# A change to a kernel

A Trainium2 kernel in raw Bass. Each change is traced through the code before it is run; then its result is given, and at the end why.

## The inputs

From the reference program:

~~~python
kernel_name = 'mk_seq_preln_d1_jaxref_r4_3d0f44'
_drawn_inputs = setup_inputs
def setup_inputs(seed: int=0):
    np.random.seed(seed)
    _w = jnp.asarray
    def _L0_attn_setup():
        import jax, jax.numpy as jnp
        import numpy as np
        HIDDEN = 1024
        NUM_HEADS = 32
        HEAD_DIM = HIDDEN // NUM_HEADS
        def _fp8_roundtrip(x):
            return x.astype(jnp.float8_e4m3fn).astype(jnp.float32)
        key = jax.random.key(seed)
        ks = jax.random.split(key, 10)
        B, S = (2, 1024)
        hidden_states = jax.random.normal(ks[0], (B, S, HIDDEN), dtype=jnp.float32)
        scale = 0.02
        def lin(kw, kb):
            w = jax.random.normal(kw, (HIDDEN, HIDDEN), dtype=jnp.float32) * scale
            b = jax.random.normal(kb, (HIDDEN,), dtype=jnp.float32) * scale
            return (w, b)
        wq, bq = lin(ks[1], ks[2])
        wk, bk = lin(ks[3], ks[4])
        wv, bv = lin(ks[5], ks[6])
        wl, bl = lin(ks[7], ks[8])
        wq, bq = (_fp8_roundtrip(wq), _fp8_roundtrip(bq))
        wk, bk = (_fp8_roundtrip(wk), _fp8_roundtrip(bk))
        wv, bv = (_fp8_roundtrip(wv), _fp8_roundtrip(bv))
        return {'hidden_states': hidden_states, 'wq': wq, 'bq': bq, 'wk': wk, 'bk': bk, 'wv': wv, 'bv': bv, 'wl': wl, 'bl': bl}
    _L0_attn_in = _L0_attn_setup()
    def _L0_ffn_setup():
        import jax, jax.numpy as jnp
        import numpy as np
        B, S, D_IN, D_OUT = (2, 512, 1024, 1024)
        E, K, R = (8, 2, 16)
        SCALING = 32.0 / 16.0
        key = jax.random.key(seed)
        ks = jax.random.split(key, 6)
        x = jax.random.normal(ks[0], (B, S, D_IN), dtype=jnp.float32)
        gate_w = jax.random.normal(ks[1], (E, D_IN), dtype=jnp.float32) * 0.02
        base_w = jax.random.normal(ks[2], (D_OUT, D_IN), dtype=jnp.float32) * 0.02
        base_b = jax.random.normal(ks[3], (D_OUT,), dtype=jnp.float32) * 0.02
        lora_A = jax.random.normal(ks[4], (E, R, D_IN), dtype=jnp.float32) * 0.02
        lora_B = jax.random.normal(ks[5], (E, D_OUT, R), dtype=jnp.float32) * 0.02
        return {'x': x, 'gate_w': gate_w, 'base_w': base_w, 'base_b': base_b, 'lora_A': lora_A, 'lora_B': lora_B}
    _L0_ffn_in = _L0_ffn_setup()
    _d = {'L0_attn_hidden_states': _L0_attn_in['hidden_states'], 'L0_attn_wq': _L0_attn_in['wq'], 'L0_attn_bq': _L0_attn_in['bq'], 'L0_attn_wk': _L0_attn_in['wk'], 'L0_attn_bk': _L0_attn_in['bk'], 'L0_attn_wv': _L0_attn_in['wv'], 'L0_attn_bv': _L0_attn_in['bv'], 'L0_attn_wl': _L0_attn_in['wl'], 'L0_attn_bl': _L0_attn_in['bl'], 'L0_ffn_gate_w': _L0_ffn_in['gate_w'], 'L0_ffn_base_w': _L0_ffn_in['base_w'], 'L0_ffn_base_b': _L0_ffn_in['base_b'], 'L0_ffn_lora_A': _L0_ffn_in['lora_A'], 'L0_ffn_lora_B': _L0_ffn_in['lora_B']}
    _x0 = _d['L0_attn_hidden_states']
    _d['L0_attn_hidden_states'] = jax.random.normal(jax.random.fold_in(jax.random.key(seed), 1), (2, 2048, 1024), dtype=_x0.dtype)
    del _x0
    return _d
def setup_inputs(seed=0):
    import zlib
    import numpy as np
    out = dict(_drawn_inputs(seed))
    spreads = {}
    factors = {'L0_attn_bq': 31.796, 'L0_attn_bk': 25.72, 'L0_attn_bv': 8.0, 'L0_ffn_base_b': 3.589}
    for name, (base, spread) in spreads.items():
        noise = np.random.default_rng([zlib.crc32(name.encode()), seed]).standard_normal(out[name].shape)
        drawn = base * np.exp(spread * noise) if base else spread * noise
        out[name] = jnp.asarray(drawn.astype(out[name].dtype))
    for name, factor in factors.items():
        out[name] = (out[name] * factor).astype(out[name].dtype)
    return out
~~~

## The kernel

This version passes the check below. Parts that the changes do not touch are left out, as marked.

~~~python
from contextlib import ExitStack
import concourse.bass as bass
from concourse import mybir
P = 128
QD = 32
NQ = P // QD
HID = 1024
HEADS = 32
HD = HID // HEADS
assert HD == QD and HEADS == QD
KC = HID // P
HALF = 512
NB = HID // HALF
EXPERTS = 8
RANK = 16
ER = EXPERTS * RANK
AG = ER + EXPERTS
LORA_SCALING = 32.0 / 16.0
# ... lines 19 to 24 stand in the diff
AX = mybir.AxisListType
F32 = mybir.dt.float32
F16 = mybir.dt.float16
I32 = mybir.dt.int32
U32 = mybir.dt.uint32
RMAX = bass.bass_isa.ReduceOp.max
GROUPS = ("k", "q", "v", "base")
MATRICES = ("k", "ag", "q", "v", "base")
K_, AG_, Q_, V_, BASE_ = range(len(MATRICES))
def block_kernel(nc, x, wT, agT, lora_b, biases, out):
    T = x.shape[0] // P
    with ExitStack() as ctx:
        def sb(name, shape, dt=F32):
            return ctx.enter_context(nc.sbuf_tensor(name, shape, dt))
        def ps(name, shape, dt=F32):
            return ctx.enter_context(nc.psum_tensor(name, shape, dt))
        def sem(name):
            return ctx.enter_context(nc.semaphore(name))
        w_hi = {g: sb(f"w_hi_{g}", [P, KC, HID], F16) for g in ("k", "q")}
        w_lo = {g: sb(f"w_lo_{g}", [P, KC, HID], F16) for g in ("k", "q")}
        v_parts = sb("v_parts", [P, 2, KC, HID], F16)
        base_parts = sb("base_parts", [P, KC, 2, HID], F16)
        w_hi["v"], w_lo["v"] = v_parts[:, 0, :, :], v_parts[:, 1, :, :]
        w_hi["base"], w_lo["base"] = base_parts[:, :, 0, :], base_parts[:, :, 1, :]
        ag_hi = sb("ag_hi", [P, KC, AG], F16)
        ag_lo = sb("ag_lo", [P, KC, AG], F16)
        lora_up = sb("lora_up", [P, HID])
        bias = {g: sb(f"bias_{g}", [P, HID]) for g in GROUPS}
# ... lines 53 to 57 left out
        NG = len(MATRICES)
        w_chunk_sum = sb("w_chunk_sum", [P, NG, KC])
        w_part_max = sb("w_part_max", [P, NG])
        w_max = sb("w_max", [P, NG])
        w_clamped = sb("w_clamped", [P, NG])
        w_exp = sb("w_exp", [P, NG], I32)
        w_scale_bits = sb("w_scale_bits", [P, NG], I32)
# ... lines 65 to 91 stand in the diff
        base_slots = base_parts[:, :, :, :].rearrange("p k a n -> p (k a n)").bitcast(F32).rearrange(
            "p (k n) -> p k n", k=KC)
        HK = KC // 2
        staged = {"k": [stage[:, k, :] for k in range(KC)],
                  "ag": [ag_stage[:, k, :] for k in range(KC)],
                  "q": [q_stage[:, k, :] for k in range(KC)],
# ... lines 98 to 109 stand in the diff
        x2_lo = sb("x2_lo", [P, KC, P], F16)
        low = sb("low", [P, ER])
        low_t = sb("low_t", [P, P])
# ... lines 113 to 117 left out
        top = sb("top", [P, QD])
        den = sb("den", [P, QD])
        inv = sb("inv", [P, QD])
# ... lines 121 to 132 left out
        acc = [ps(f"acc{i}", [P, HALF]) for i in range(3)]
        turn_ps = ps("turn_ps", [P, HID])
        attn_ps = ps("attn_ps", [P, HID])
# ... lines 136 to 143 left out
        max_all = sem("max_all")
        scale_step = sem("scale_step")
        scale_ready = sem("scale_ready")
# ... lines 147 to 152 stand in the diff
        lo_reduced = sem("lo_reduced")
        flag_ready = sem("flag_ready")
        w_lo_done = sem("w_lo_done")
        diag_zero = sem("diag_zero")
# ... lines 157 to 159 left out
        y_stored = sem("y_stored")
# ... lines 161 to 168 left out
        k_acc = sem("k_acc")
        q_acc = sem("q_acc")
        v_acc = sem("v_acc")
        k_biased = sem("k_biased")
        q_biased = sem("q_biased")
        v_biased = sem("v_biased")
# ... lines 175 to 180 stand in the diff
        top_ready = sem("top_ready")
        shifted = sem("shifted")
        exped = sem("exped")
        den_ready = sem("den_ready")
        inv_ready = sem("inv_ready")
        prob_ready = sem("prob_ready")
        pt_ready = sem("pt_ready")
        ctx_acc = sem("ctx_acc")
        ctx_turned = sem("ctx_turned")
        x1_ready = sem("x1_ready")
# ... lines 191 to 196 left out
        x2t_done = sem("x2t_done")
        x2hi_ready = sem("x2hi_ready")
# ... lines 199 to 210 left out
        low_ready = sem("low_ready")
        low_turned = sem("low_turned")
        lowt_ready = sem("lowt_ready")
# ... lines 214 to 220 stand in the diff
            return ap[bass.ds(t * P, P), :]
        def pipeline(eng, step, tail):
            step(0, prev=False, nxt=True)
# ... lines 224 to 228 left out
        def _(sp):
            sp.dma_start(ld, rows(x, 0)).then_inc(ld_loaded, 16)
            def load(g):
                src = wT[GROUPS.index(g)]
                for k in order[g]:
                    if g == "v":
                        sp.wait_ge(w_lo_done, order["k"].index(k) + 1)
                    elif g == "base" and k >= HK:
                        sp.wait_ge(w_lo_done, V_ * KC + order["v"].index(k) + 1)
                    sp.dma_start(staged[g][k], src[k * P:(k + 1) * P, :]).then_inc(w_loaded[g][k], 16)
            load("k")
            sp.dma_start(ag_stage, agT.rearrange("(k p) n -> p k n", p=P)).then_inc(ag_loaded, 16)
            load("q")
            for b, g in enumerate(GROUPS):
                sp.dma_start(bias[g][:, :], biases[b:b + 1, :].to_broadcast([P, HID])).then_inc(const_loaded, 16)
# ... lines 244 to 247 left out
            load("base")
            sp.wait_ge(w_lo_done, n_split)
            sp.dma_start(res, rows(x, 0)).then_inc(res_loaded, 16)
            def store(p):
                sp.wait_ge(base_free, 2 * p + 4)
                sp.dma_start(rows(out, p), y).then_inc(y_stored, 16)
            def step(t, prev, nxt):
# ... lines 255 to 257 left out
                if prev:
                    sp.wait_ge(x1_ready, t)
                    sp.dma_start(res, rows(x, t)).then_inc(res_loaded, 16)
                    store(t - 1)
            pipeline(sp, step, lambda t: store(t - 1))
            sp.wait_ge(y_stored, 16 * (T + 1))
        @block.gpsimd
        def _(pool):
            def root(t, i, mv_ready, var_ready, root_ready, rstd_ready):
                pool.wait_ge(mv_ready, t + 1)
                nc.gpsimd.tensor_tensor(var[:, i:i + 1], mv[:, i, 1:2], eps[:, :], ALU.add).then_inc(var_ready, 1)
# ... lines 269 to 272 left out
                nc.gpsimd.tensor_tensor(rstd[:, i:i + 1], root_var[:, i:i + 1], x_scale[:, :],
                                        ALU.mult).then_inc(rstd_ready, 1)
            nc.gpsimd.memset(ident[:, :], 0.0).then_inc(ident_zero, 1)
            pool.wait_ge(ident_zero, 1)
            nc.gpsimd.affine_select(out=ident[:, :], in_=ident[:, :], compare_op=ALU.not_equal, fill=1.0, base=0,
                                    pattern=[[-1, P]], channel_multiplier=1).then_inc(consts_set, 1)
            for e in range(EXPERTS):
                nc.gpsimd.memset(expert_no[:, e:e + 1], float(e)).then_inc(consts_set, 1)
            nc.gpsimd.memset(eps[:, :], LN_EPS).then_inc(consts_set, 1)
            nc.gpsimd.memset(pow_half[:, :], -0.5).then_inc(consts_set, 1)
# ... lines 283 to 289 stand in the diff
                    pool.wait_ge(w_lo_done, BASE_ * KC)
                    nc.gpsimd.memset(diag, 0.0).then_inc(diag_zero, 1)
                    pool.drain()
                pool.wait_ge(max_part, j + 1)
                nc.gpsimd.partition_all_reduce(w_max[:, j:j + 1], w_part_max[:, j:j + 1], P, RMAX).then_inc(max_all, 1)
            pool.wait_ge(const_loaded, 16 * (len(GROUPS) + 1))
            def norm2(p):
                root(p, 1, mv2, var2, root2, rstd2)
# ... lines 298 to 330 stand in the diff
            pipeline(pool, step, tail)
        @block.scalar
        def _(act):
            magnitudes = [part[:, :, :].rearrange("p k n -> p (k n)") for part in (x2_hi, x2_lo)]
            def sums(g):
                j = MATRICES.index(g)
                for i, k in enumerate(order[g]):
                    if g == "ag":
                        act.wait_ge(ag_loaded, 16)
                    else:
                        act.wait_ge(w_loaded[g][k], 16)
                    n = j * KC + i
                    if n >= 2:
                        act.wait_ge(sum_chunk, n - 1)
                    nc.scalar.activation(magnitudes[n % 2][:, 0:staged[g][k].shape[-1]], staged[g][k], ACT.Abs,
                                         accum_out=w_chunk_sum[:, j, k:k + 1]).then_inc(sum_chunk, 1)
            def high_parts(g, hi):
                j = MATRICES.index(g)
                act.wait_ge(scale_ready, j + 1)
                for k in order[g][:ACT_HI]:
                    if g == "base" and k >= HK:
                        act.wait_ge(w_lo_done, BASE_ * KC + k - HK + 1)
                    nc.scalar.activation(hi[:, k, :], staged[g][k], ACT.Copy,
                                         scale=w_scale[:, j:j + 1]).then_inc(w_hi_act, 1)
            def rows_hi(t, dst, done, ready):
                for h in range(2):
                    act.wait_ge(done, 2 * t + h + 1)
                    c = KC // 2
                    nc.scalar.copy(dst[:, h * c:(h + 1) * c, :],
                                   turn_ps[:, h * HALF:(h + 1) * HALF].rearrange("p (k n) -> p k n", k=c)
# ... lines 361 to 374 stand in the diff
            def low_copy(p):
# ... lines 376 to 400 stand in the diff
                low_copy(t - 1)
            pipeline(act, step, tail)
        @block.vector
        def _(dve):
            nc.vector.memset(low[:, :], 0.0).then_inc(base_free, 2)
            nc.vector.memset(logits[:, :], 0.0).then_inc(y_stored, 16)
            def prepare(g, hi, lo):
                j = MATRICES.index(g)
                dve.wait_ge(sum_chunk, KC * (j + 1))
                nc.vector.tensor_reduce(w_part_max[:, j:j + 1], w_chunk_sum[:, j, :], AX.X,
                                        ALU.max).then_inc(max_part, 1)
                dve.wait_ge(max_all, j + 1)
                nc.vector.tensor_scalar(w_clamped[:, j:j + 1], w_max[:, j:j + 1], 2.0 ** -90, None,
                                        ALU.max).then_inc(scale_step, 1)
                dve.wait_ge(scale_step, 2 * j + 1)
                nc.vector.tensor_single_scalar(w_exp[:, j:j + 1], w_clamped[:, j:j + 1].bitcast(I32), 0x7F800000,
                                               ALU.bitwise_and).then_inc(scale_step, 1)
                dve.wait_ge(scale_step, 2 * j + 2)
                nc.vector.tensor_scalar(w_scale_bits[:, j:j + 1], w_exp[:, j:j + 1], -1.0,
                                        float((W_SCALE_EXP + 254) << 23), ALU.mult, ALU.add).then_inc(scale_ready, 1)
                nc.vector.tensor_scalar(w_undo_bits[:, j:j + 1], w_exp[:, j:j + 1],
                                        float((W_SCALE_EXP + X_SCALE_EXP) << 23), None, ALU.subtract
                                        ).then_inc(undo_ready, 1)
                dve.wait_ge(scale_ready, j + 1)
                if g == "v":
                    dve.wait_ge(w_lo_done, V_ * KC)
                for i, k in enumerate(order[g]):
                    if g == "base" and k >= HK:
# ... lines 429 to 431 left out
                    else:
                        nc.vector.tensor_scalar(hi[:, k, :], staged[g][k], w_scale[:, j:j + 1], None,
                                                ALU.mult).then_inc(w_hi_dve, 1)
                        dve.wait_ge(w_hi_dve, j * (KC - ACT_HI) + i - ACT_HI + 1)
                    nc.vector.scalar_tensor_tensor(out=lo[:, k, :], in0=staged[g][k],
                                                   scalar=w_scale[:, j:j + 1], in1=hi[:, k, :], op0=ALU.mult,
                                                   op1=ALU.subtract).then_inc(w_lo_done, 1)
            def lora_scaling():
                nc.vector.tensor_tensor(lora_scale0[:, :], w_undo[:, AG_:AG_ + 1], w_scale[:, BASE_:BASE_ + 1],
                                        ALU.mult).then_inc(lora_scaled, 1)
                dve.wait_ge(lora_scaled, 1)
                nc.vector.tensor_scalar(lora_scale[:, :], lora_scale0[:, :], 2.0 ** X_SCALE_EXP * LORA_SCALING,
                                        None, ALU.mult).then_inc(lora_scaled, 1)
                dve.wait_ge(lora_scaled, 2)
            def flag_low_parts():
                dve.wait_ge(lo_squared, 1)
                nc.vector.tensor_reduce(lo_top[:, :], low_ps[:, 0:P], AX.X, ALU.max,
                                        apply_absolute_value=True).then_inc(lo_step, 1)
# ... lines 450 to 454 left out
            def ln_stats(i, src, mean_ready):
                for h in range(2):
                    nc.vector.bn_stats(stats[:, i, h, :], src[:, h * HALF:(h + 1) * HALF])
                dve.drain()
                nc.vector.bn_aggr(mv[:, i, :], stats[:, i, :, :].rearrange("p a b -> p (a b)")).then_inc(mean_ready, 1)
            def normalise(t, i, src, rstd_ready, ready):
                dve.wait_ge(rstd_ready, t + 1)
                nc.vector.tensor_scalar(xn, src, mv[:, i, 0:1], rstd[:, i:i + 1], ALU.subtract,
                                        ALU.mult).then_inc(ready, 1)
            def rows_lo(t, dst, hi, hi_ready, ready):
                c = KC // 2
                for h in range(2):
                    dve.wait_ge(hi_ready, 2 * t + h + 1)
# ... lines 468 to 477 stand in the diff
            ln_stats(0, ld, mv1)
            normalise(0, 0, ld, rstd1, xn1_ready)
            rows_lo(0, x_lo, x_hi, xhi_ready, xlo_ready)
            prepare("k", w_hi["k"], w_lo["k"])
            prepare("ag", ag_hi, ag_lo)
# ... lines 483 to 488 stand in the diff
                                        ALU.mult)
                dve.drain()
                nc.vector.max(best[:, :], logits[:, :]).then_inc(best_ready, 1)
                dve.wait_ge(best_ready, p + 1)
                nc.vector.tensor_tensor(gap[:, :], best[:, 1:2], best[:, 0:1], ALU.subtract).then_inc(gap_ready, 1)
# ... lines 494 to 497 left out
                nc.vector.tensor_scalar(e_sum[:, :], e2[:, :], 1.0, None, ALU.add).then_inc(e_summed, 1)
# ... lines 499 to 501 left out
                nc.vector.tensor_tensor(w2[:, :], e2[:, :], w1[:, :], ALU.mult).then_inc(w2_ready, 1)
                dve.wait_ge(no_ready, p + 1)
                nc.vector.tensor_scalar(hot1[:, :], expert_no[:, :], best_no[:, 0:1], w1[:, 0:1], ALU.is_equal,
                                        ALU.mult).then_inc(hots_ready, 1)
                dve.wait_ge(w2_ready, p + 1)
                nc.vector.tensor_scalar(hot2[:, :], expert_no[:, :], best_no[:, 1:2], w2[:, 0:1], ALU.is_equal,
                                        ALU.mult).then_inc(hots_ready, 1)
                dve.wait_ge(hots_ready, 2 * p + 2)
                nc.vector.tensor_tensor(w_full[:, :], hot1[:, :], hot2[:, :], ALU.add).then_inc(full_ready, 1)
                dve.wait_ge(full_ready, p + 1)
                nc.vector.scalar_tensor_tensor(
                    out=low[:, :].rearrange("p (e r) -> p e r", e=EXPERTS),
                    in0=acc[0][:, 0:ER].rearrange("p (e r) -> p e r", e=EXPERTS), scalar=lora_scale[:, 0:1],
                    in1=w_full[:, :].unsqueeze(2).to_broadcast([P, EXPERTS, RANK]),
                    op0=ALU.mult, op1=ALU.mult).then_inc(low_ready, 1)
            def finish(p, n):
# ... lines 518 to 523 stand in the diff
            def attention_end(p):
                dve.wait_ge(ctx_acc, p + 1)
                nc.vector.transpose(ev_heads, attn_ps[:, :].rearrange("p (t h) -> p h t", t=QD)
                                    ).then_inc(ctx_turned, 1)
# ... lines 528 to 580 stand in the diff
                if nxt:
                    dve.wait_ge(v_acc, 2 * t + 2)
# ... lines 583 to 585 left out
                dve.wait_ge(scored, t + 1)
                scores = attn_ps[:, :].rearrange("p (t c) -> p t c", t=QD)
                s3 = soft.rearrange("p (t c) -> p t c", t=QD)
                nc.vector.tensor_reduce(top[:, :], scores, AX.X, ALU.max).then_inc(top_ready, 1)
# ... lines 590 to 608 stand in the diff
                    publish_flag()
                dve.wait_ge(pt_ready, t + 1)
            def tail(t):
                attention_end(t - 1)
                ln_stats(1, x1, mv2)
# ... lines 614 to 620 stand in the diff
        @block.tensor
        def _(pe):
            pe.wait_ge(consts_set, EXPERTS + 4)
            def turn_rows(t, xn_ready, done):
                pe.wait_ge(xn_ready, t + 1)
                for k in range(KC):
                    mm = nc.tensor.transpose(turn_ps[:, k * P:(k + 1) * P], xn[:, k * P:(k + 1) * P], ident[:, :])
# ... lines 628 to 635 stand in the diff
                for k in range(KC):
                    nc.tensor.matmul(dst, x_hi[:, k, :], w_hi[g][:, k, cols], start=(k == 0), stop=False)
                    if moving is not None:
                        attend_one(moving, first + k)
                if any_low is None:
                    for k in range(KC):
                        nc.tensor.matmul(dst, x_hi[:, k, :], w_lo[g][:, k, cols], start=False, stop=False)
                else:
                    with pe.If(any_low > 0):
                        for k in range(KC):
                            nc.tensor.matmul(dst, x_hi[:, k, :], w_lo[g][:, k, cols], start=False, stop=False)
                for k in range(KC):
                    mm = nc.tensor.matmul(dst, x_lo[:, k, :], w_hi[g][:, k, cols], start=False, stop=(k == KC - 1))
                    if k == KC - 1:
                        mm.then_inc(done, 1)
                    if moving is not None:
                        small = attend_one(moving, first + KC + k)
                if attended is not None:
                    small.then_inc(attended, 1)
            def square_low_parts(g):
                for k in range(KC):
                    for c in range(HID // P):
                        part = w_lo[g][:, k, c * P:(c + 1) * P]
                        mm = nc.tensor.matmul(low_ps[:, 0:P], part, part, start=(g == "k" and k == 0 and c == 0),
                                              stop=(g == "v" and k == KC - 1 and c == HID // P - 1))
                if g == "v":
                    mm.then_inc(lo_squared, 1)
            def experts(p):
                pe.wait_ge(x2hi_ready, 2 * p + 2)
                pe.wait_ge(x2lo_ready, 2 * p + 2)
                dst = acc[0][:, 0:AG]
                for k in range(KC):
                    nc.tensor.matmul(dst, x2_hi[:, k, :], ag_hi[:, k, :], start=(k == 0), stop=False)
                    nc.tensor.matmul(dst, x2_hi[:, k, :], ag_lo[:, k, :], start=False, stop=False)
                    mm = nc.tensor.matmul(dst, x2_lo[:, k, :], ag_hi[:, k, :], start=False, stop=(k == KC - 1))
                mm.then_inc(ag_acc, 1)
# ... lines 672 to 689 stand in the diff
                    nc.tensor.matmul(acc[1 + n][:, :], low_t[:, :], lora_up[:, n * HALF:(n + 1) * HALF],
# ... lines 691 to 697 stand in the diff
                pe.wait_ge(xhi_ready, 2 * t + 2)
                pe.wait_ge(xlo_ready, 2 * t + 2)
                if not prev:
                    pe.wait_ge(w_lo_done, (K_ + 1) * KC)
                else:
                    pe.wait_ge(q_biased, 2 * t)
                project(t, "k", 0, 0, k_acc, any_low[0])
# ... lines 705 to 716 stand in the diff
                if not prev:
                    square_low_parts("k")
                    square_low_parts("q")
                if not prev:
                    pe.wait_ge(w_lo_done, (V_ + 1) * KC)
                project(t, "v", 0, 1, v_acc, any_low[0])
                if prev:
                    turn_rows(t - 1, xn2_ready, x2t_done)
                pe.wait_ge(q_biased, 2 * t + 1)
                project(t, "v", 1, 2, v_acc, any_low[0])
                if not prev:
                    square_low_parts("v")
                if prev:
                    pe.wait_ge(q_biased, 2 * t + 2)
                    experts(t - 1)
                if nxt:
# ... lines 733 to 751 stand in the diff
                    any_low[0] = pe.value_load(lo_flag_int[0:1, 0:1], min_val=0, max_val=1)
# ... lines 753 to 759 stand in the diff
                experts(t - 1)
                pe.wait_ge(base_free, 2 * t)
                dense(0)
                turn_low(t - 1)
                dense(1)
# ... lines 765 to 790 left out
~~~

## The check

Each version is built for the chip and then run in the instruction-level simulator with its race detector on. The run must end, and the outputs must be finite and agree with the reference within bounds. A version can fail by a data race, a semaphore race, a deadlock, NaN or inf, wrong values, a read of memory that it has not written, or a refusal by the build. The simulator fills memory that was never written with NaN and refuses most reads of bytes that still belong to an earlier tile. The race detector takes semaphore waits and drains, with what follows from them, as order. Queue order serves between TensorE's matmuls and transposes, except in the row-tile case below; on another engine it does not order a compute instruction's write after an earlier compute instruction's read, whatever the distance. It also counts as data races, when nothing orders them, two engines on one PSUM bank and 32-partition quadrant, reads included; two matmuls from different row tiles of one tiling mode into one bank and quadrant; and two Pool instructions in which different Q7 cores both read or both write the same 16 partitions, the cores being counted from each operand's start partition. A wait on an engine's compute instruction covers its earlier compute instructions. Most reads of SBUF or PSUM bytes last written under another tensor's name are refused, padding included.

## Change 1, to the kernel above

~~~diff
--- before.py
+++ after.py
@@ -19,6 +19,7 @@
 LN_EPS = 1e-5
 X_SCALE_EXP = 8
 W_SCALE_EXP = 14
+A_SCALE_EXP = 14
 SCORE_SCALE = 1.0 / float(HD) ** 0.5
 ALU = mybir.AluOpType
 ACT = mybir.ActivationFunctionType
@@ -65,27 +66,40 @@
         w_undo_bits = sb("w_undo_bits", [P, NG], I32)
         w_scale = w_scale_bits[:, :].bitcast(F32)
         w_undo = w_undo_bits[:, :].bitcast(F32)
+        a_bias_max = sb("a_bias_max", [P, 3])
+        a_bound = sb("a_bound", [P, 3])
+        a_clamped = sb("a_clamped", [P, 3])
+        a_exp = sb("a_exp", [P, 3], I32)
+        a_scale_bits = sb("a_scale_bits", [P, 3], I32)
+        a_undo_bits = sb("a_undo_bits", [P, 3], I32)
+        a_scale = a_scale_bits[:, :].bitcast(F32)
+        a_undo = a_undo_bits[:, :].bitcast(F32)
+        acc_to_a = sb("acc_to_a", [P, 3])
+        score_undo0 = sb("score_undo0", [P, 1])
+        score_undo = sb("score_undo", [P, 1])
+        ctx_undo = sb("ctx_undo", [P, 1])
         lora_scale0 = sb("lora_scale0", [P, 1])
         lora_scale = sb("lora_scale", [P, 1])
         block_diag_len = QD * P
-        work = sb("work", [P, block_diag_len + 9 * HID])
+        work = sb("work", [P, block_diag_len + 10 * HID])
         at = [0]
         def carve(n):
             at[0] += n
             return work[:, at[0] - n:at[0]]
         stage = work[:, 0:KC * HID].rearrange("p (k n) -> p k n", k=KC)
-        diag = carve(block_diag_len).rearrange("p (t c) -> p t c", t=QD)
+        diag = carve(block_diag_len).bitcast(F16).rearrange("p (t a c) -> p t a c", t=QD, a=2)
         res = carve(HID)
         x1 = carve(HID)
         soft = carve(HID)
-        pt = carve(HID)
+        y = carve(HID)
         assert at[0] == KC * HID
         ld = carve(HID)
         xn = carve(HID)
         ev = carve(HID)
-        kt = carve(HID)
+        k_parts = carve(HID).bitcast(F16).rearrange("p (t a c) -> p t a c", t=QD, a=2)
         turned = carve(HID)
-        ag_stage = work[:, at[0] - 2 * HID:at[0] - 2 * HID + KC * AG].rearrange("p (k n) -> p k n", k=KC)
+        parts = carve(HID).bitcast(F16).rearrange("p (t a c) -> p t a c", t=QD, a=2)
+        ag_stage = work[:, at[0] - 3 * HID:at[0] - 3 * HID + KC * AG].rearrange("p (k n) -> p k n", k=KC)
         assert KC * AG <= 2 * HID
         q_stage = v_parts[:, :, :, :].rearrange("p a k n -> p (a k n)").bitcast(F32).rearrange(
             "p (k n) -> p k n", k=KC)
@@ -98,12 +112,10 @@
                   "v": [stage[:, k, :] for k in range(KC)],
                   "base": [base_slots[:, HK + k, :] if k < HK else stage[:, k, :] for k in range(KC)]}
         order = {g: [*range(KC)] if g in ("ag", "base") else [*range(HK, KC), *range(HK)] for g in MATRICES}
-        y = kt
         lo_top = sb("lo_top", [P, 1])
         lo_flag = sb("lo_flag", [P, 1])
         lo_flag_all = sb("lo_flag_all", [P, 1])
         lo_flag_int = sb("lo_flag_int", [P, 1], I32)
-        turned3 = turned.rearrange("p (t c) -> p t c", t=QD)
         x_hi = sb("x_hi", [P, KC, P], F16)
         x_lo = sb("x_lo", [P, KC, P], F16)
         x2_hi = sb("x2_hi", [P, KC, P], F16)
@@ -147,6 +159,7 @@
         undo_ready = sem("undo_ready")
         w_hi_act = sem("w_hi_act")
         w_hi_dve = sem("w_hi_dve")
+        a_step = sem("a_step")
         lo_squared = sem("lo_squared")
         lo_step = sem("lo_step")
         lo_flagged = sem("lo_flagged")
@@ -175,6 +188,14 @@
         kt_ready = sem("kt_ready")
         qt_ready = sem("qt_ready")
         vt_ready = sem("vt_ready")
+        k_hi_ready = sem("k_hi_ready")
+        q_hi_ready = sem("q_hi_ready")
+        v_hi_ready = sem("v_hi_ready")
+        p_hi_ready = sem("p_hi_ready")
+        k_lo_ready = sem("k_lo_ready")
+        q_lo_ready = sem("q_lo_ready")
+        v_lo_ready = sem("v_lo_ready")
+        p_lo_ready = sem("p_lo_ready")
         qdiag_ready = sem("qdiag_ready")
         vdiag_ready = sem("vdiag_ready")
         scored = sem("scored")
@@ -214,7 +235,11 @@
         base_acc = sem("base_acc")
         base_free = sem("base_free")
         block = ctx.enter_context(nc.Block())
-        ACT_QUADRANTS, POOL_QUADRANTS = (0, 1, 2), (3,)
+        ACT_QUADRANTS, DVE_QUADRANTS = (0, 1), (2, 3)
+        turned3 = turned.rearrange("p (t c) -> p t c", t=QD)
+        def spread_quadrant(copy, g, ready):
+            s = slice(g * QD, (g + 1) * QD)
+            copy(diag[s, :, :, s], parts[s, :, :, :]).then_inc(ready, 1)
         ACT_HI = 5
         n_split = NG * KC
         def rows(ap, t):
@@ -283,7 +308,14 @@
             nc.gpsimd.memset(x_scale[:, :], 2.0 ** X_SCALE_EXP).then_inc(consts_set, 1)
             pool.wait_ge(consts_set, EXPERTS + 4)
             root(0, 0, mv1, var1, root1, rstd1)
+            def k_low_part(t):
+                pool.wait_ge(k_hi_ready, t + 1)
+                nc.gpsimd.tensor_tensor(k_parts[:, :, 1, :], turned3, k_parts[:, :, 0, :],
+                                        ALU.subtract).then_inc(k_lo_ready, 1)
             for j in range(NG):
+                if j == V_:
+                    k_low_part(0)
+                    pool.drain()
                 if j == BASE_:
                     pool.wait_ge(xn1_ready, 1)
                     root(1, 0, mv1, var1, root1, rstd1)
@@ -298,33 +330,18 @@
             def base_bias(p):
                 pool.wait_ge(xn2_ready, p + 1)
                 nc.gpsimd.tensor_tensor(x1, x1, bias["base"][:, :], ALU.add).then_inc(x1_biased, 1)
-            def spread(ready):
-                for g in POOL_QUADRANTS:
-                    s = slice(g * QD, (g + 1) * QD)
-                    nc.gpsimd.tensor_copy(diag[s, :, s], turned3[s, :, :]).then_inc(ready, 1)
-                    pool.drain()
             def step(t, prev, nxt):
                 if prev and nxt:
                     pool.wait_ge(xn1_ready, t + 1)
                     root(t + 1, 0, mv1, var1, root1, rstd1)
                 if prev:
+                    pool.wait_ge(scored, t)
+                    k_low_part(t)
                     norm2(t - 1)
-                pool.drain()
-                pool.wait_ge(diag_zero, 1)
-                pool.wait_ge(qt_ready, t + 1)
-                if prev:
-                    pool.wait_ge(ctx_acc, t)
-                spread(qdiag_ready)
-                if prev:
                     base_bias(t - 1)
                 else:
                     pool.wait_ge(lo_flagged, 1)
                     nc.gpsimd.partition_all_reduce(lo_flag_all[:, :], lo_flag[:, :], P, RMAX).then_inc(lo_reduced, 1)
-                pool.drain()
-                pool.wait_ge(diag_zero, 1)
-                pool.wait_ge(vt_ready, t + 1)
-                pool.wait_ge(scored, t + 1)
-                spread(vdiag_ready)
             def tail(t):
                 norm2(t - 1)
                 base_bias(t - 1)
@@ -361,14 +378,11 @@
                                    ).then_inc(ready, 1)
             def spread(ready):
                 for g in ACT_QUADRANTS:
-                    s = slice(g * QD, (g + 1) * QD)
-                    nc.scalar.copy(diag[s, :, s], turned3[s, :, :]).then_inc(ready, 1)
+                    spread_quadrant(nc.scalar.copy, g, ready)
             rows_hi(0, x_hi, xt_done, xhi_ready)
-            for g in ("k", "ag", "q", "v"):
+            for g in ("k", "ag", "q"):
                 sums(g)
                 high_parts(g, ag_hi if g == "ag" else w_hi[g])
-            sums("base")
-            act.wait_ge(diag_zero, 1)
             def gate_exp(p):
                 act.wait_ge(gap_ready, p + 1)
                 nc.scalar.activation(e2[:, :], gap[:, :], ACT.Exp).then_inc(e2_ready, 1)
@@ -376,25 +390,45 @@
                 act.wait_ge(low_turned, p + 1)
                 nc.scalar.copy(low_t[:, :], low_ps[:, 0:P]).then_inc(lowt_ready, 1)
             def step(t, prev, nxt):
+                act.wait_ge(kt_ready, t + 1)
+                if prev:
+                    act.wait_ge(scored, t)
+                nc.scalar.copy(k_parts[:, :, 0, :], turned3).then_inc(k_hi_ready, 1)
+                if not prev:
+                    sums("v")
+                    high_parts("v", w_hi["v"])
+                    sums("base")
+                if prev:
+                    rows_hi(t - 1, x2_hi, x2t_done, x2hi_ready)
                 act.wait_ge(qt_ready, t + 1)
                 if prev:
                     act.wait_ge(ctx_acc, t)
+                nc.scalar.copy(parts[:, :, 0, :], turned3).then_inc(q_hi_ready, 1)
+                if not prev:
+                    act.wait_ge(diag_zero, 1)
+                act.wait_ge(q_lo_ready, t + 1)
                 spread(qdiag_ready)
-                if not prev:
+                if prev:
+                    gate_exp(t - 1)
+                else:
                     high_parts("base", w_hi["base"])
-                if prev:
-                    rows_hi(t - 1, x2_hi, x2t_done, x2hi_ready)
-                    gate_exp(t - 1)
                 if nxt:
                     act.wait_ge(v_acc, 2 * t + 2)
                     rows_hi(t + 1, x_hi, xt_done, xhi_ready)
+                act.wait_ge(vt_ready, t + 1)
+                act.wait_ge(qdiag_ready, NQ * (t + 1))
+                nc.scalar.copy(parts[:, :, 0, :], turned3).then_inc(v_hi_ready, 1)
+                act.wait_ge(v_lo_ready, t + 1)
+                act.wait_ge(scored, t + 1)
+                spread_quadrant(nc.scalar.copy, ACT_QUADRANTS[0], vdiag_ready)
+                act.wait_ge(shifted, t + 1)
+                nc.scalar.activation(soft, soft, ACT.Exp, scale=score_undo[:, 0:1]).then_inc(exped, 1)
+                spread_quadrant(nc.scalar.copy, ACT_QUADRANTS[1], vdiag_ready)
                 if prev:
                     low_copy(t - 1)
-                act.wait_ge(shifted, t + 1)
-                nc.scalar.activation(soft, soft, ACT.Exp, scale=SCORE_SCALE).then_inc(exped, 1)
-                act.wait_ge(vt_ready, t + 1)
-                act.wait_ge(scored, t + 1)
-                spread(vdiag_ready)
+                act.wait_ge(pt_ready, t + 1)
+                act.wait_ge(vdiag_ready, NQ * (t + 1))
+                nc.scalar.copy(parts[:, :, 0, :], turned3).then_inc(p_hi_ready, 1)
             def tail(t):
                 rows_hi(t - 1, x2_hi, x2t_done, x2hi_ready)
                 gate_exp(t - 1)
@@ -468,10 +502,40 @@
                     nc.vector.tensor_tensor(dst[:, h * c:(h + 1) * c, :],
                                             turn_ps[:, h * HALF:(h + 1) * HALF].rearrange("p (k n) -> p k n", k=c),
                                             hi[:, h * c:(h + 1) * c, :], ALU.subtract).then_inc(ready, 1)
-            def add_bias(t, n, g, j, bank, acc_done, biased):
+            a_steps = [0]
+            def a_next(instruction):
+                instruction.then_inc(a_step, 1)
+                a_steps[0] += 1
+                dve.wait_ge(a_step, a_steps[0])
+            def attention_scale(i, g):
+                j, one = MATRICES.index(g), slice(i, i + 1)
+                nc.vector.tensor_reduce(a_bias_max[:, one], bias[g][:, :], AX.X, ALU.max,
+                                        apply_absolute_value=True).then_inc(a_step, 1)
+                a_steps[0] += 1
+                dve.wait_ge(a_step, a_steps[0])
+                a_next(nc.vector.scalar_tensor_tensor(out=a_bound[:, one], in0=w_max[:, j:j + 1], scalar=float(HID),
+                                                      in1=a_bias_max[:, one], op0=ALU.mult, op1=ALU.add))
+                a_next(nc.vector.tensor_scalar(a_clamped[:, one], a_bound[:, one], 2.0 ** -90, None, ALU.max))
+                a_next(nc.vector.tensor_single_scalar(a_exp[:, one], a_clamped[:, one].bitcast(I32), 0x7F800000,
+                                                      ALU.bitwise_and))
+                a_next(nc.vector.tensor_scalar(a_scale_bits[:, one], a_exp[:, one], -1.0,
+                                               float((A_SCALE_EXP + 254) << 23), ALU.mult, ALU.add))
+                a_next(nc.vector.tensor_scalar(a_undo_bits[:, one], a_exp[:, one], float(A_SCALE_EXP << 23), None,
+                                               ALU.subtract))
+                a_next(nc.vector.tensor_tensor(acc_to_a[:, one], w_undo[:, j:j + 1], a_scale[:, one], ALU.mult))
+                a_next(nc.vector.tensor_scalar(bias[g][:, :], bias[g][:, :], a_scale[:, one], None, ALU.mult))
+            def undo_scales():
+                a_next(nc.vector.tensor_tensor(score_undo0[:, :], a_undo[:, 0:1], a_undo[:, 1:2], ALU.mult))
+                a_next(nc.vector.tensor_scalar(score_undo[:, :], score_undo0[:, :], SCORE_SCALE, None, ALU.mult))
+                a_next(nc.vector.tensor_scalar(ctx_undo[:, :], a_undo[:, 2:3], 2.0 ** -A_SCALE_EXP, None, ALU.mult))
+            def low_part(t, hi_ready, lo_ready):
+                dve.wait_ge(hi_ready, t + 1)
+                nc.vector.tensor_tensor(parts[:, :, 1, :], turned3, parts[:, :, 0, :],
+                                        ALU.subtract).then_inc(lo_ready, 1)
+            def add_bias(t, n, g, i, bank, acc_done, biased):
                 dve.wait_ge(acc_done, 2 * t + n + 1)
                 s = slice(n * HALF, (n + 1) * HALF)
-                nc.vector.scalar_tensor_tensor(out=ev[:, s], in0=acc[bank][:, :], scalar=w_undo[:, j:j + 1],
+                nc.vector.scalar_tensor_tensor(out=ev[:, s], in0=acc[bank][:, :], scalar=acc_to_a[:, i:i + 1],
                                                in1=bias[g][:, s], op0=ALU.mult, op1=ALU.add).then_inc(biased, 1)
             ev_heads = ev.rearrange("p (h d) -> p h d", h=HEADS)
             dve.wait_ge(ld_loaded, 16)
@@ -483,6 +547,9 @@
             prepare("q", w_hi["q"], w_lo["q"])
             dve.wait_ge(const_loaded, 16 * (len(GROUPS) + 1))
             dve.wait_ge(consts_set, EXPERTS + 4)
+            dve.wait_ge(undo_ready, Q_ + 1)
+            attention_scale(0, "k")
+            attention_scale(1, "q")
             def gating(p):
                 dve.wait_ge(ag_acc, p + 1)
                 nc.vector.tensor_scalar(logits[:, :], acc[0][:, ER:AG], w_undo[:, AG_:AG_ + 1], None,
@@ -518,6 +585,7 @@
                 s = slice(n * HALF, (n + 1) * HALF)
                 if n == 0:
                     dve.wait_ge(x1_biased, p + 1)
+                    dve.wait_ge(y_stored, 16 * (p + 1))
                 dve.wait_ge(base_acc, 2 * p + n + 1)
                 nc.vector.scalar_tensor_tensor(out=y[:, s], in0=acc[1 + n][:, :], scalar=w_undo[:, BASE_:BASE_ + 1],
                                                in1=x1[:, s], op0=ALU.mult, op1=ALU.add).then_inc(base_free, 1)
@@ -528,53 +596,64 @@
                 dve.wait_ge(ctx_turned, p + 1)
                 dve.wait_ge(res_loaded, 16 * (p + 1))
                 dve.wait_ge(base_free, 2 * p + 2)
-                nc.vector.tensor_tensor(x1, ev, res, ALU.add).then_inc(x1_ready, 1)
+                nc.vector.scalar_tensor_tensor(out=x1, in0=ev, scalar=ctx_undo[:, 0:1], in1=res, op0=ALU.mult,
+                                               op1=ALU.add).then_inc(x1_ready, 1)
                 dve.wait_ge(x1_ready, p + 1)
             def norm2(p):
                 dve.wait_ge(xt_done, 2 * p + 2)
                 normalise(p, 1, x1, rstd2, xn2_ready)
             def step(t, prev, nxt):
-                add_bias(t, 0, "k", K_, 0, k_acc, k_biased)
+                add_bias(t, 0, "k", 0, 0, k_acc, k_biased)
                 if nxt:
                     dve.wait_ge(ld_loaded, 16 * (t + 2))
                     ln_stats(0, ld, mv1)
-                add_bias(t, 1, "k", K_, 1, k_acc, k_biased)
+                add_bias(t, 1, "k", 0, 1, k_acc, k_biased)
                 dve.wait_ge(k_biased, 2 * t + 2)
                 if prev:
-                    dve.wait_ge(y_stored, 16 * t)
-                nc.vector.transpose(kt.rearrange("p (t h) -> p h t", t=QD), ev_heads).then_inc(kt_ready, 1)
+                    dve.wait_ge(p_lo_ready, t)
+                nc.vector.transpose(turned.rearrange("p (t h) -> p h t", t=QD), ev_heads).then_inc(kt_ready, 1)
                 dve.wait_ge(kt_ready, t + 1)
                 if prev:
                     attention_end(t - 1)
                 else:
                     prepare("v", w_hi["v"], w_lo["v"])
-                add_bias(t, 0, "q", Q_, 2, q_acc, q_biased)
+                    dve.wait_ge(undo_ready, V_ + 1)
+                    attention_scale(2, "v")
+                    undo_scales()
+                add_bias(t, 0, "q", 1, 2, q_acc, q_biased)
                 if prev:
                     ln_stats(1, x1, mv2)
-                add_bias(t, 1, "q", Q_, 0, q_acc, q_biased)
+                add_bias(t, 1, "q", 1, 0, q_acc, q_biased)
+                if prev:
+                    norm2(t - 1)
                 dve.wait_ge(q_biased, 2 * t + 2)
-                if prev:
-                    dve.wait_ge(vdiag_ready, NQ * t)
+                dve.wait_ge(k_lo_ready, t + 1)
                 nc.vector.transpose(turned.rearrange("p (t h) -> p h t", t=QD), ev_heads).then_inc(qt_ready, 1)
-                if prev:
-                    norm2(t - 1)
-                else:
+                low_part(t, q_hi_ready, q_lo_ready)
+                if not prev:
+                    dve.wait_ge(diag_zero, 1)
+                dve.wait_ge(q_lo_ready, t + 1)
+                for g in DVE_QUADRANTS:
+                    spread_quadrant(nc.vector.tensor_copy, g, qdiag_ready)
+                if not prev:
                     normalise(1, 0, ld, rstd1, xn1_ready)
                     prepare("base", w_hi["base"], w_lo["base"])
                     dve.wait_ge(undo_ready, NG)
                     lora_scaling()
                 dve.wait_ge(qt_ready, t + 1)
-                add_bias(t, 0, "v", V_, 1, v_acc, v_biased)
+                add_bias(t, 0, "v", 2, 1, v_acc, v_biased)
                 if prev:
                     rows_lo(t - 1, x2_lo, x2_hi, x2hi_ready, x2lo_ready)
                 if prev and nxt:
                     dve.wait_ge(x2t_done, 2 * t)
                     normalise(t + 1, 0, ld, rstd1, xn1_ready)
-                add_bias(t, 1, "v", V_, 2, v_acc, v_biased)
+                add_bias(t, 1, "v", 2, 2, v_acc, v_biased)
                 dve.wait_ge(v_biased, 2 * t + 2)
+                dve.wait_ge(q_lo_ready, t + 1)
                 dve.wait_ge(qdiag_ready, NQ * (t + 1))
                 nc.vector.transpose(turned.rearrange("p (t d) -> p d t", t=QD),
                                     ev.rearrange("p (h d) -> p d h", h=HEADS)).then_inc(vt_ready, 1)
+                low_part(t, v_hi_ready, v_lo_ready)
                 dve.wait_ge(vt_ready, t + 1)
                 if prev:
                     gating(t - 1)
@@ -590,19 +669,22 @@
                 dve.wait_ge(top_ready, t + 1)
                 nc.vector.tensor_tensor(s3, scores, top[:, :].unsqueeze(2).to_broadcast([P, QD, QD]),
                                         ALU.subtract).then_inc(shifted, 1)
+                dve.wait_ge(v_lo_ready, t + 1)
+                for g in DVE_QUADRANTS:
+                    spread_quadrant(nc.vector.tensor_copy, g, vdiag_ready)
                 dve.wait_ge(exped, t + 1)
                 nc.vector.tensor_reduce(den[:, :], s3, AX.X, ALU.add).then_inc(den_ready, 1)
                 dve.wait_ge(den_ready, t + 1)
                 nc.vector.reciprocal(inv[:, :], den[:, :]).then_inc(inv_ready, 1)
                 dve.wait_ge(inv_ready, t + 1)
-                nc.vector.tensor_tensor(s3, s3, inv[:, :].unsqueeze(2).to_broadcast([P, QD, QD]),
-                                        ALU.mult).then_inc(prob_ready, 1)
+                nc.vector.scalar_tensor_tensor(out=s3, in0=s3, scalar=2.0 ** A_SCALE_EXP,
+                                               in1=inv[:, :].unsqueeze(2).to_broadcast([P, QD, QD]), op0=ALU.mult,
+                                               op1=ALU.mult).then_inc(prob_ready, 1)
                 if prev:
                     finish(t - 1, 0)
                 dve.wait_ge(prob_ready, t + 1)
-                if prev:
-                    dve.wait_ge(ctx_acc, t)
-                nc.vector.transpose(pt, soft).then_inc(pt_ready, 1)
+                nc.vector.transpose(turned, soft).then_inc(pt_ready, 1)
+                low_part(t, p_hi_ready, p_lo_ready)
                 if prev:
                     finish(t - 1, 1)
                 else:
@@ -614,7 +696,6 @@
                 norm2(t - 1)
                 rows_lo(t - 1, x2_lo, x2_hi, x2hi_ready, x2lo_ready)
                 gating(t - 1)
-                dve.wait_ge(y_stored, 16 * t)
                 finish(t - 1, 0)
                 finish(t - 1, 1)
             pipeline(dve, step, tail)
@@ -628,8 +709,10 @@
                     if k % (KC // 2) == KC // 2 - 1:
                         mm.then_inc(done, 1)
             def attend_one(moving, i):
-                return nc.tensor.matmul(attn_ps[:, i * QD:(i + 1) * QD], diag[:, i, :],
-                                        moving[:, i * QD:(i + 1) * QD], start=True, stop=True)
+                dst = attn_ps[:, i * QD:(i + 1) * QD]
+                nc.tensor.matmul(dst, diag[:, i, 0, :], moving[:, i, 0, :], start=True, stop=False)
+                nc.tensor.matmul(dst, diag[:, i, 0, :], moving[:, i, 1, :], start=False, stop=False)
+                return nc.tensor.matmul(dst, diag[:, i, 1, :], moving[:, i, 0, :], start=False, stop=True)
             def project(t, g, n, bank, done, any_low, moving=None, first=0, attended=None):
                 cols = slice(n * HALF, (n + 1) * HALF)
                 dst = acc[bank][:, :]
@@ -672,18 +755,20 @@
             def turn_low(p):
                 pe.wait_ge(low_ready, p + 1)
                 nc.tensor.transpose(low_ps[:, 0:P], low[:, :], ident[:, :]).then_inc(low_turned, 1)
-            def dense(n, moving=None, tokens=range(0)):
+            def dense(n, moving=None):
                 cols = slice(n * HALF, (n + 1) * HALF)
                 dst = acc[1 + n][:, :]
-                parts = ((x2_hi, w_hi["base"]), (x2_hi, w_lo["base"]), (x2_lo, w_hi["base"]))
-                for m in range(3 * KC):
-                    rows_part, w_part = parts[m % 3]
+                parts_of = ((x2_hi, w_hi["base"]), (x2_hi, w_lo["base"]), (x2_lo, w_hi["base"]))
+                steps = len(parts_of) * KC
+                for m in range(steps):
+                    rows_part, w_part = parts_of[m % 3]
                     nc.tensor.matmul(dst, rows_part[:, m // 3, :], w_part[:, m // 3, cols], start=(m == 0),
                                      stop=False)
-                    if m < len(tokens):
-                        small = attend_one(moving, tokens[m])
-                        if tokens[m] == QD - 1:
-                            small.then_inc(scored, 1)
+                    if moving is not None:
+                        for i in range(m * QD // steps, (m + 1) * QD // steps):
+                            small = attend_one(moving, i)
+                if moving is not None:
+                    small.then_inc(scored, 1)
             def dense_lora(p):
                 pe.wait_ge(lowt_ready, p + 1)
                 for n in range(NB):
@@ -691,7 +776,7 @@
                                      start=False, stop=True).then_inc(base_acc, 1)
             def context_ready(p):
                 pe.wait_ge(vdiag_ready, NQ * (p + 1))
-                pe.wait_ge(pt_ready, p + 1)
+                pe.wait_ge(p_lo_ready, p + 1)
             turn_rows(0, xn1_ready, xt_done)
             any_low = [None]
             def step(t, prev, nxt):
@@ -705,12 +790,12 @@
                 if prev:
                     pe.wait_ge(base_free, 2 * t - 1)
                     context_ready(t - 1)
-                project(t, "k", 1, 1, k_acc, any_low[0], moving=pt if prev else None)
+                project(t, "k", 1, 1, k_acc, any_low[0], moving=parts if prev else None)
                 if prev:
                     pe.wait_ge(base_free, 2 * t)
                 else:
                     pe.wait_ge(w_lo_done, (Q_ + 1) * KC)
-                project(t, "q", 0, 2, q_acc, any_low[0], moving=pt if prev else None, first=2 * KC,
+                project(t, "q", 0, 2, q_acc, any_low[0], moving=parts if prev else None, first=2 * KC,
                         attended=ctx_acc if prev else None)
                 pe.wait_ge(k_biased, 2 * t + 2)
                 project(t, "q", 1, 0, q_acc, any_low[0])
@@ -733,19 +818,19 @@
                     if prev:
                         pe.wait_ge(x2lo_ready, 2 * t)
                     turn_rows(t + 1, xn1_ready, xt_done)
-                pe.wait_ge(kt_ready, t + 1)
+                pe.wait_ge(k_lo_ready, t + 1)
                 pe.wait_ge(qdiag_ready, NQ * (t + 1))
                 if prev:
                     pe.wait_ge(ctx_turned, t)
                     pe.wait_ge(v_biased, 2 * t + 1)
-                    dense(0, kt, range(3 * KC))
+                    dense(0, k_parts)
                     turn_low(t - 1)
                     pe.wait_ge(v_biased, 2 * t + 2)
-                    dense(1, kt, range(3 * KC, QD))
+                    dense(1)
                     dense_lora(t - 1)
                 else:
                     for i in range(QD):
-                        small = attend_one(kt, i)
+                        small = attend_one(k_parts, i)
                     small.then_inc(scored, 1)
                     pe.wait_ge(w_lo_done, n_split)
                     pe.wait_ge(flag_ready, 1)
@@ -753,7 +838,7 @@
             def tail(t):
                 context_ready(t - 1)
                 for i in range(QD):
-                    small = attend_one(pt, i)
+                    small = attend_one(parts, i)
                 small.then_inc(ctx_acc, 1)
                 turn_rows(t - 1, xn2_ready, x2t_done)
                 pe.wait_ge(low_ready, t - 1)
~~~

### Trace

1. The diff in its order.
   - Constants and buffers: `A_SCALE_EXP`; thirteen small scale tiles of one or three columns. `work` grows by 4 KiB per partition. `diag`, `k_parts` and `parts` become fp16 hi/lo views, `pt` and `kt` go, `y` gets its own slot.
   - Semaphores: `a_step`, and `k/q/v/p_hi_ready` and `k/q/v/p_lo_ready`.
   - Spreading: quadrants 0,1 on ACT and 2,3 on DVE, through `spread_quadrant`.
   - Pool: `k_low_part` added (before `j == V_`, and in each later step); spreads, their drains and waits removed.
   - ACT: the `v` and `base` sums move into step 0; hi copies of k, q, v, p; `rows_hi(t-1)` and `gate_exp(t-1)` reordered.
   - DVE: `attention_scale`, `undo_scales`, `low_part`; `norm2` moved; a `y_stored` wait in `finish`; transposes all go to `turned`.
   - PE: three matmuls per `attend_one`, scores all inside `dense(0)`, waits on `k_lo_ready` and `p_lo_ready`.

2. Layout. In units of HID, `diag` is 0–4, `res` 4–5, `x1` 5–6, `soft` 6–7, `y` 7–8, so the assertion `at[0] == KC * HID` holds. Then come `ld` 8, `xn` 9, `ev` 10, `k_parts` 11, `turned` 12, `parts` 13. `ag_stage` starts at 14−3 = 11, and its 1088 columns cover `k_parts` and 64 columns of `turned`. `diag` has 32·2·128 = 8192 fp16 values, equal to 4096 words. The large tiles come to about 218 KiB against 224 KiB active. The passing version already holds about 214 KiB, so the 208 KiB figure with DMA scratch is not its limit. The exact total cannot be formed because tile lines are omitted.

3. Are the scales right? `w_max` is a maximum over row sums of absolute weights, about 17, so `a_bound` is near 17·1024 and its exponent is 14. The scale bits are (268−141)<<23, which is 2^0; the undo is 2^0 as well. Values stay far below the fp16 limit. Probabilities times 2^14 reach at most 16384. The undo `a_undo * 2^-14` removes that factor, and `score_undo` removes both the k and q scales. Each link waits on `a_step`, and the in-place bias scaling comes after the `const_loaded` wait. No wrong value follows.

4. First trip, k. Could DVE's write to `turned` hit readers of `ag_stage`? DVE waited on later ACT sums of q (`sum_chunk` 24) and on its own later `a_step`, which cover the reads. `kt_ready` = 1 lets ACT write `k_parts` hi; `k_hi_ready` = 1 lets Pool write lo. Only then does Pool reduce for `j = 3`. ACT goes on to `sums("v")` without waiting for Pool, and DVE's `prepare("v")` waits on `max_all` 4, which comes afterwards. No cycle.

5. First trip, q. DVE waits `k_lo_ready` 1 before overwriting `turned`. ACT, after `sums("base")`, waits `qt_ready` 1 and copies hi; DVE writes lo; both then spread after `q_lo_ready` 1 and `diag_zero`. Pool's memset waits `w_lo_done` 32, which `prepare("v")` has already delivered. Four increments give `qdiag_ready` = 4. `high_parts("base")` waits on `scale_ready` 5, given by DVE after its spreads. This closes.

6. First trip, v. With `prev` false ACT makes no `gate_exp` call. `rows_hi(1)` needs `xn1_ready` 2, which DVE gives before the v evictions. ACT then waits `vt_ready` 1 and raises `v_hi_ready` to 1; DVE's `low_part` continues. Step 0 gets through. The last copy of p waits `pt_ready` and `vdiag_ready` 4, and DVE spreads quadrants 2,3 before it waits on `exped`. ACT spreads quadrant 0 before the exp and quadrant 1 after it, so four are reached.

7. Step t = 1, early part. ACT waits `kt_ready` 2 and `scored` 1, both available, and copies k. Pool runs `root(2, ...)`, then `k_low_part(1)`, then `norm2(0)`. DVE's earlier `norm2(0)` needs `rstd2` 1, reached after the k copy. PE turns `xn2` after v's first half, so ACT's `rows_hi(0, x2_hi, ...)` passes. It then copies q, raising `q_hi_ready` to 2. DVE writes q lo, spreads, and reaches the v evictions. ACT spreads quadrants 0,1.

8. Step t = 1, the next ACT instruction. The changed order is `spread(qdiag_ready)`, then `if prev: gate_exp(t - 1)`, then `rows_hi(t + 1, ...)`, then `act.wait_ge(vt_ready, t + 1)` and the copy with `.then_inc(v_hi_ready, 1)`. `gate_exp(0)` begins with `act.wait_ge(gap_ready, p + 1)`, so ACT needs `gap_ready` ≥ 1. Who raises it? In the printed lines only `gating(p)` does, with `.then_inc(gap_ready, 1)` on DVE.

9. Where does DVE call `gating(0)`? In step 1 the order is the v transpose (`vt_ready` = 2), then `low_part(t, v_hi_ready, v_lo_ready)`, then `dve.wait_ge(vt_ready, t + 1)`, then `if prev: gating(t - 1)`. `low_part` starts with `dve.wait_ge(hi_ready, t + 1)`, here `v_hi_ready` ≥ 2. Step 0 left `v_hi_ready` at 1.

10. Can another route break this? The second increment of `v_hi_ready` is ACT's copy, which is behind `gate_exp(0)` in ACT's own stream. The Trainium skill's overview gives each engine one instruction stream with semaphores between streams, so ACT cannot skip its wait. `gating(0)` was not called in step 0, where `prev` is false. The initial credits visible (`base_free` by 2, `y_stored` by 16) do not touch `gap_ready`. The omitted lines inside `gating` would themselves run after the blocked `low_part`. In the old order DVE had no `v_hi_ready` wait before `gating`, so that cycle is new.

11. The other engines do not relieve it. PE can compute `experts(0)` and raise `ag_acc`, but DVE has not reached `gating`. PE then stops at the dense stage or at `turn_low(0)`, whose `low_ready` comes from DVE. Pool finishes `base_bias(0)` and stops in its next step. SP waits in `store(0)` on `base_free` 4.

12. Remaining places. `y` is protected by `y_stored` 16·(p+1): 16 at p = 0 from the memset, 32 at p = 1 after the first store. `diag` reuse for v waits on `scored` on ACT, and on DVE through the score reading before its spreads. `dense(0)` places all 32 tokens over 24 steps, since 24·32/24 = 32. The three matmuls in `attend_one` start and finish one 32-column group before the next, so the zero-region clearing noted under PSUM in the Trainium skill cuts no open attention group.

13. Weighing. Values, layout and step 0 show no fault. The certain finding is at t = 1: ACT waits for `gap_ready` 1, behind DVE's `v_hi_ready` 2 wait, and DVE waits for a copy behind ACT's wait. It holds on every schedule, so a deadlock in the second row tile is the forecast.

Verdict before the run: it deadlocks (chance of passing: 3 in 100).

### Result

The version deadlocked.

~~~text
DeadlockException: Deadlock detected!
simulate(): machine quiescent with 45 timeline(s) still parked — deadlock:
  core 0 I-2063: parked on SemWait { wait: SyncWait { sync_type: semaphore, id: 214, ant_name: Some("low_ready"), wait_mode: sem_ge_reg, wait_value: None, wait_reg: Some("PE_PE_pipeline_fori_1592_i_snap_1595") }, receive_overhead_ns: 29 }
~~~

## Trying a fix

Steps 8 to 10 found this fault. The parked PE wait on `low_ready` is its consequence: `turn_low` needs `gating`, which sits behind `low_part`'s wait on `v_hi_ready`, while ACT's copy sits behind `gate_exp`. Calling `gating` first restores its place after the `vt_ready` wait.

~~~diff
--- before.py
+++ after.py
@@ -654,8 +654,8 @@
                 nc.vector.transpose(turned.rearrange("p (t d) -> p d t", t=QD),
                                     ev.rearrange("p (h d) -> p d h", h=HEADS)).then_inc(vt_ready, 1)
+                dve.wait_ge(vt_ready, t + 1)
+                if prev:
+                    gating(t - 1)
                 low_part(t, v_hi_ready, v_lo_ready)
-                dve.wait_ge(vt_ready, t + 1)
-                if prev:
-                    gating(t - 1)
                 if nxt:
                     dve.wait_ge(v_acc, 2 * t + 2)
~~~

With `gating` first, `gap_ready` frees `gate_exp`; ACT then finishes `rows_hi`, whose `xn1_ready` input DVE supplied earlier, and copies v. `v_lo_ready` still precedes both vdiag spreads, and every count is unchanged. The q and p low parts have no such cycle, since their copies need nothing from later DVE work. The remaining risk is a race or wrong value in later row tiles that the deadlock hid; the buffer reuses traced in the printed lines are all guarded. Chance of passing: 86 in 100.

The patched version passed the check.

The run confirms that the moved `low_part` call ends the deadlock and that no race or wrong value was hidden in the later row tiles; the patched version was not run on a chip. The patch cures the fault and adds no wait. It gives up doing v's low part on DVE ahead of `gating`, so that part now follows the whole gate chain. Reordering ACT's stream would be another place to mend.

## Why change 1 failed

The rule that decides is from the overview in the Trainium skill: each engine has one instruction stream, and streams meet only at semaphores. Two streams that each wait for an increment that the other issues only after its own wait stop for good; a chip would hang too (not run). Before the change DVE waited for no ACT copy between the v transpose and `gating`, so `gating` was reached.

The trace in hindsight. The forecast was right, by the right cause; steps 8 to 10 decided it. The passing run bears them out, and PE stopped at one of the two places that step 11 offered.

Step 1 is false in two details: the diff adds ten small scale tiles, not thirteen (`a_scale` and `a_undo` are views), and not all transposes go to `turned`, since the one in `attention_end` still writes `ev_heads`. Neither bears on the verdict.

Step 2 left the space total open because tile lines are omitted; the deadlock arose in simulation, so the build accepted it. Steps 3 and 12, on values and `diag` reuse, are borne out by the patched version. Step 10 set aside the omitted lines of `gating` soundly, since they run after the blocked `low_part`.

To carry over. When a hand-off between two engines is inserted into both streams, list for the engine that signals the waits that stand before its half, and check that none needs, directly or through a third engine, something the waiting engine issues after its own half. Do this for each kind of trip; here it is the first trip where the conditional work runs that shows the cycle.
